# A change to a kernel

A Trainium2 kernel in raw Bass. Each change is traced through the code before it is run; then its result is given, and at the end why.

## The reference

~~~python
import numpy as np
import jax
import jax.numpy as jnp
def _softmax(x, axis=-1):
    return jax.nn.softmax(x, axis=axis)
def _gelu(x):
    return jax.nn.gelu(x, approximate=True)
def _silu(x):
    return jax.nn.silu(x)
def _sigmoid(x):
    return jax.nn.sigmoid(x)
def _layernorm(x, axis=-1, eps=1e-05):
    m = jnp.mean(x, axis=axis, keepdims=True)
    v = jnp.var(x, axis=axis, keepdims=True)
    return (x - m) / jnp.sqrt(v + eps)
def _scatter_add(tgt, idx, src, axis=0):
    return tgt.at[idx].add(src)
def _segment_sum(src, seg, n):
    return jax.ops.segment_sum(src, seg, n)
kernel_name = 'mk_metaformer_d1_conv_nhwc768_r4_6bacf0'
def setup_inputs(seed: int=0):
    np.random.seed(seed)
    _w = jnp.asarray
    def _rec_inputs():
        import jax
        import jax.numpy as jnp
        _gk = jax.random.key(seed)
        x = -0.0005963 + 1.001 * jax.random.normal(jax.random.fold_in(_gk, 1), (4, 32, 32, 192), jnp.float32)
        return x
    x = _rec_inputs()
    def _L0_conv_setup():
        import jax, jax.numpy as jnp
        import numpy as np
        B, H, W, DIM, HEADS = (4, 32, 32, 192, 12)
        HD = DIM // HEADS
        key = jax.random.key(seed)
        ks = jax.random.split(key, 5)
        return {'x': jax.random.normal(ks[0], (B, H, W, DIM), jnp.float32), 'qkv_w': jax.random.normal(ks[1], (3 * DIM, DIM), jnp.float32) * 0.02, 'qkv_b': jnp.zeros((3 * DIM,), jnp.float32), 'proj_w': jax.random.normal(ks[2], (DIM, DIM), jnp.float32) * 0.02, 'proj_b': jnp.zeros((DIM,), jnp.float32), 'rel_pos_h': jax.random.normal(ks[3], (2 * H - 1, HD), jnp.float32) * 0.02, 'rel_pos_w': jax.random.normal(ks[4], (2 * W - 1, HD), jnp.float32) * 0.02}
    _L0_conv_all = _L0_conv_setup()
    _L0_conv_in = {k: v for k, v in _L0_conv_all.items() if k in ('qkv_w', 'qkv_b', 'proj_w', 'proj_b', 'rel_pos_h', 'rel_pos_w')}
    del _L0_conv_all
    def _L0_ffn_setup():
        import jax, jax.numpy as jnp
        import numpy as np
        NUM_EXPERT = 8
        TOP_K = 1
        key = jax.random.key(seed)
        ks = jax.random.split(key, 6)
        B, S, D, E, F = (8, 512, 192, 8, 469)
        scale = 0.02
        return {'x': jax.random.normal(ks[0], (B, S, D), dtype=jnp.float32), 'Wg': jax.random.normal(ks[1], (E, D), dtype=jnp.float32) * scale, 'bg': jnp.zeros((E,), dtype=jnp.float32), 'W1': jax.random.normal(ks[2], (E, F, D), dtype=jnp.float32) * scale, 'W2': jax.random.normal(ks[3], (E, F, D), dtype=jnp.float32) * scale, 'W3': jax.random.normal(ks[4], (E, D, F), dtype=jnp.float32) * scale}
    _L0_ffn_all = _L0_ffn_setup()
    _L0_ffn_in = {k: v for k, v in _L0_ffn_all.items() if k in ('Wg', 'bg', 'W1', 'W2', 'W3')}
    del _L0_ffn_all
    return {'x': x, 'L0_conv_qkv_w': _L0_conv_in['qkv_w'], 'L0_conv_qkv_b': _L0_conv_in['qkv_b'], 'L0_conv_proj_w': _L0_conv_in['proj_w'], 'L0_conv_proj_b': _L0_conv_in['proj_b'], 'L0_conv_rel_pos_h': _L0_conv_in['rel_pos_h'], 'L0_conv_rel_pos_w': _L0_conv_in['rel_pos_w'], 'L0_ffn_Wg': _L0_ffn_in['Wg'], 'L0_ffn_bg': _L0_ffn_in['bg'], 'L0_ffn_W1': _L0_ffn_in['W1'], 'L0_ffn_W2': _L0_ffn_in['W2'], 'L0_ffn_W3': _L0_ffn_in['W3']}
def reference(x, L0_conv_qkv_w, L0_conv_qkv_b, L0_conv_proj_w, L0_conv_proj_b, L0_conv_rel_pos_h, L0_conv_rel_pos_w, L0_ffn_Wg, L0_ffn_bg, L0_ffn_W1, L0_ffn_W2, L0_ffn_W3):
    import jax
    import jax.numpy as jnp
    def _L0_conv_ref(x, qkv_w, qkv_b, proj_w, proj_b, rel_pos_h, rel_pos_w):
        import jax, jax.numpy as jnp
        import numpy as np
        B, H, W, DIM, HEADS = (4, 32, 32, 192, 12)
        HD = DIM // HEADS
        b, h, w, dim = x.shape
        heads = HEADS
        hd = dim // heads
        n = h * w
        scale = hd ** (-0.5)
        xf = x.reshape(b, n, dim)
        qkv = xf @ qkv_w.T + qkv_b
        qkv = qkv.reshape(b, n, 3, heads, hd)
        qkv = jnp.transpose(qkv, (2, 0, 3, 1, 4)).reshape(3, b * heads, n, hd)
        q, k, v = (qkv[0], qkv[1], qkv[2])
        idx_h = jnp.arange(h)[:, None] - jnp.arange(h)[None, :] + (h - 1)
        idx_w = jnp.arange(w)[:, None] - jnp.arange(w)[None, :] + (w - 1)
        Rh = rel_pos_h[idx_h]
        Rw = rel_pos_w[idx_w]
        r_q = q.reshape(b * heads, h, w, hd)
        rel_h = jnp.einsum('bhwc,hkc->bhwk', r_q, Rh)
        rel_w = jnp.einsum('bhwc,wkc->bhwk', r_q, Rw)
        bias = (rel_h[:, :, :, :, None] + rel_w[:, :, :, None, :]).reshape(b * heads, n, n)
        attn = jax.nn.softmax(jnp.einsum('bnd,bmd->bnm', q * scale, k) + bias, axis=-1)
        out = jnp.einsum('bnm,bmd->bnd', attn, v)
        out = out.reshape(b, heads, n, hd).transpose(0, 2, 1, 3).reshape(b, n, dim)
        out = out @ proj_w.T + proj_b
        return out.reshape(b, h, w, dim)
    def _L0_ffn_ref(x, Wg, bg, W1, W2, W3):
        import jax, jax.numpy as jnp
        import numpy as np
        NUM_EXPERT = 8
        TOP_K = 1
        B, S, D = x.shape
        E = Wg.shape[0]
        xf = x.reshape(B * S, D)
        gate = xf @ Wg.T + bg
        vals, idx = jax.lax.top_k(gate, TOP_K)
        probs = jax.nn.softmax(vals, axis=-1)
        dispatch = jnp.sum(jax.nn.one_hot(idx, E, dtype=x.dtype) * probs[..., None], axis=1)
        h = jax.nn.silu(jnp.einsum('td,efd->tef', xf, W1)) * jnp.einsum('td,efd->tef', xf, W2)
        out = jnp.einsum('tef,edf,te->td', h, W3, dispatch)
        return out.reshape(B, S, D)
    def _gn(v, G=32, eps=1e-05):
        B_, H_, W_, C_ = v.shape
        g = v.reshape(B_, H_, W_, G, C_ // G)
        m = jnp.mean(g, axis=(1, 2, 4), keepdims=True)
        s = jnp.var(g, axis=(1, 2, 4), keepdims=True)
        return ((g - m) / jnp.sqrt(s + eps)).reshape(v.shape)
    def _ln_c(v, eps=1e-06):
        m = jnp.mean(v, axis=-1, keepdims=True)
        s = jnp.var(v, axis=-1, keepdims=True)
        return (v - m) / jnp.sqrt(s + eps)
    def _ln_t(v, eps=1e-05):
        m = jnp.mean(v, axis=-1, keepdims=True)
        s = jnp.var(v, axis=-1, keepdims=True)
        return (v - m) / jnp.sqrt(s + eps)
    def _to_tokens(v):
        B_, H_, W_, C_ = v.shape
        return v.reshape(B_, H_ * W_, C_)
    def _from_tokens(t, like):
        return t.reshape(like.shape)
    x = x + _L0_conv_ref(_ln_c(x), L0_conv_qkv_w, L0_conv_qkv_b, L0_conv_proj_w, L0_conv_proj_b, L0_conv_rel_pos_h, L0_conv_rel_pos_w)
    t = _to_tokens(x)
    t = t + _L0_ffn_ref(_ln_t(t), L0_ffn_Wg, L0_ffn_bg, L0_ffn_W1, L0_ffn_W2, L0_ffn_W3)
    x = _from_tokens(t, x)
    return x
_drawn_inputs = setup_inputs
def setup_inputs(seed=0):
    import zlib
    import numpy as np
    out = dict(_drawn_inputs(seed))
    spreads = {'L0_conv_qkv_b': (0.0, 0.326), 'L0_conv_proj_b': (0.0, 0.1), 'L0_ffn_bg': (0.0, 0.79)}
    factors = {'L0_conv_qkv_w': 8.0,
     'L0_conv_rel_pos_h': 8.0,
     'L0_conv_rel_pos_w': 8.0,
     'L0_ffn_Wg': 3.602,
     'L0_ffn_W1': 3.376,
     'L0_ffn_W2': 3.343,
     'L0_ffn_W3': 3.348}
    for name, (base, spread) in spreads.items():
        noise = np.random.default_rng([zlib.crc32(name.encode()), seed]).standard_normal(out[name].shape)
        drawn = base * np.exp(spread * noise) if base else spread * noise
        out[name] = jnp.asarray(drawn.astype(out[name].dtype))
    for name, factor in factors.items():
        out[name] = (out[name] * factor).astype(out[name].dtype)
    return out
~~~

## The kernel

This version passes the check below. Parts that the changes do not touch are left out, as marked.

~~~python
from contextlib import ExitStack
import concourse.bass as bass
from concourse import mybir
F32 = mybir.dt.float32
F16 = mybir.dt.float16
I32 = mybir.dt.int32
U32 = mybir.dt.uint32
ALU = mybir.AluOpType
ACT = mybir.ActivationFunctionType
AX = mybir.AxisListType.X
P = 128
B, H, W, D = 4, 32, 32, 192
HEADS, HD = 12, 16
N = H * W
T = B * N
TT = T // P
C = D // 2
BH = B * HEADS
HALF = 512
STEPS = T // HALF
TPS = HALF // P
# ... lines 22 to 28 left out
class Step:
    def __init__(self, n, group, slot, total, known):
        self.n, self.group, self.slot, self.total, self.known = n, group, slot, total, known
    def before(self, k):
        return not self.known or self.n >= k
    def after(self, k):
        return not self.known or self.n + k < self.total
def steps(engine, total, unroll, body):
    groups = total // unroll
    for j in range(unroll):
        body(Step(j, 0, j, total, True))
    if groups > 2:
        with engine.Fori(1, groups - 1) as g:
            for j in range(unroll):
                body(Step(unroll * g + j, g, j, total, False))
    for n in range(max(unroll, unroll * (groups - 1)), total):
        body(Step(n, n // unroll, n % unroll, total, True))
# ... lines 46 to 49 left out
def project(nc, g):
# ... lines 51 to 58 left out
    with ExitStack() as ctx:
        sb = lambda name, shape, dt=F32: ctx.enter_context(nc.sbuf_tensor(name, shape, dt))
        sem = lambda name: ctx.enter_context(nc.semaphore(name))
# ... lines 62 to 65 left out
        ones = sb("ones_rows", [P, HALF], F16)
# ... lines 67 to 70 left out
        xn = sb("xn", [P, 2, TPS, D])
        xt = [sb("xt_hi_top", [P, 2, HALF], F16), sb("xt_lo_top", [P, 2, HALF], F16), sb("xt_tail", [P, 2, HALF], F16)]
        k_hi, k_lo = sb("k_hi", [P, 2, 2, HALF], F16), sb("k_lo", [P, 2, 2, HALF], F16)
# ... lines 74 to 80 stand in the diff
        x_loaded = [sem(f"x_loaded{c}") for c in range(len(X_CHUNKS))]
        w_loaded, bias_loaded, ident_loaded, table_loaded = sem("w_loaded"), sem("bias_loaded"), sem("ident_loaded"), sem("table_loaded")
# ... lines 83 to 89 stand in the diff
        v_ready, v_copied = sem("v_ready"), sem("v_copied")
        q_stored = sem("q_stored")
        k_stored = [sem(f"k_stored{j}") for j in range(2)]
        rel_ready, rel_hi_done, rel_lo_done = sem("rel_ready"), sem("rel_hi_done"), sem("rel_lo_done")
        rel_stored = g.rel_stored
        def parts(m):
# ... lines 96 to 165 left out
        def _(pool):
# ... lines 167 to 184 left out
            nc.gpsimd.tensor_tensor(table_lo[:], table[:], table_hi[:], ALU.subtract).then_inc(table_chain, 1)
            pool.wait_ge(table_chain, 2)
            for h in range(GH):
                for dst, of in ((t_hi, table_hi), (t_lo, table_lo)):
                    nc.gpsimd.tensor_scalar(dst[:, :, :, h], of[:].rearrange("p (a s) -> p a s", a=2), head_mask[:, h:h + 1], None,
                                            ALU.mult).then_inc(blocks_ready, 1)
# ... lines 191 to 198 stand in the diff
        @block.vector
        def _(dve):
            def statistics(tiles):
                for t in tiles:
# ... lines 203 to 335 left out
            def transposes(n):
                j = n % 2
                if n == 0:
                    pe.wait_ge(xn_first, TPS)
                else:
                    pe.wait_ge(xn_next, TPS * n)
                    pe.wait_ge(xt_lo_ready, 2 * n)
                for i in range(TPS):
                    last = nc.tensor.transpose(ps[:, T_PS, i * P:(i + 1) * P], xn[:, j, i, 0:P], g.ident[:])
                last.then_inc(xt_ps_ready, 1)
                for i in range(TPS):
                    last = nc.tensor.transpose(ps[0:64, T_PS + 1, i * P:(i + 1) * P], xn[:, j, i, P:D], g.ident[:])
                last.then_inc(xt_ps_ready, 1)
# ... lines 349 to 406 left out
    for at, src in ((0, k_hi), (K_LO, k_lo), (LOWER, k_hi)):
# ... lines 408 to 410 left out
        for at, src in ((0, (q_hi, q_lo)[i]), (LOWER, (q_lo, q_hi)[i])):
            sp.dma_start(q[at:at + HD, 2 * i:2 * i + 2, :], copies(src, 2)).then_inc(inc, 16)
def load_positions(sp, g, head, slot):
    q, inc = g.q_side[slot], g.loaded[slot]
    for i in range(2):
        quarters = slice(2 * i, 2 * i + 2)
        for part in range(2):
            at = LOWER if part != i else 0
            rows, cols = (g.rel_split[axis, part, :, head, slot, :].rearrange("(a r) n -> r a n", a=2) for axis in range(2))
# ... lines 420 to 426 left out
def attention(nc, g):
    SLOTS = B
# ... lines 429 to 433 left out
    BANKS = 3
    MAX_AT, TURNED_AT, TURN = 8, 13, 2 * KT + 2
    HIGH = HD + 2 * HS
    with ExitStack() as ctx:
        sb = lambda name, shape, dt=F32: ctx.enter_context(nc.sbuf_tensor(name, shape, dt))
        sem = lambda name: ctx.enter_context(nc.semaphore(name))
        q_side, k_side, loaded, consts_loaded = g.q_side, g.k_side, g.loaded, g.att_consts_loaded
        values = [sb(f"values{j}", [P, KT, 2 * HD]) for j in range(SLOTS)]
        probs = sb("probs", [P, RING, HALF])
# ... lines 443 to 449 stand in the diff
        ring_ps = [ctx.enter_context(nc.psum_tensor(f"ring_ps{i}", [P, HALF], F32)) for i in range(BANKS)]
        out_ps = ctx.enter_context(nc.psum_tensor("out_ps", [P, QN], F32))
# ... lines 452 to 454 left out
        max_loaded = [sem(f"max_loaded{j}") for j in range(SLOTS)]
        values_ready = sem("values_ready")
        raw_ready, tile_max = sem("raw_ready"), sem("tile_max")
        max_repeated, max_t_ready, max_copied = sem("max_repeated"), sem("max_t_ready"), sem("max_copied")
# ... lines 459 to 464 stand in the diff
        def slot(s, ahead=0):
            return (s.slot + ahead) % SLOTS
        def head(s, ahead=0):
            return s.group + (s.slot + ahead) // SLOTS
        block = ctx.enter_context(nc.Block())
        @block.sync
        def _(sp):
# ... lines 472 to 478 left out
            def step(s):
                if s.after(3):
                    if s.before(1):
                        sp.wait_ge(scores_ready, 16 * s.n)
                    load_products(sp, g, head(s, 3), slot(s, 3))
                if s.after(1):
                    store_max(s.n + 1, slot(s, 1))
                if s.after(3):
                    load_positions(sp, g, head(s, 3), slot(s, 3))
            steps(sp, BH, SLOTS, step)
        @block.gpsimd
        def _(pool):
# ... lines 491 to 501 left out
            def step(s):
                if s.before(4):
                    pool.wait_ge(group_done, PAIR_TILES * (s.n - SLOTS + 1))
# ... lines 505 to 511 stand in the diff
            pe.wait_ge(ident_cast, 1)
            def raw_scores(n, j, t, reused):
                if reused:
                    pe.wait_ge(tile_max, KT * n + t - 1)
                for quarter in (0, 2, 1, 3):
                    at = quarter // 2 * LOWER
                    keys = slice(quarter * QN, (quarter + 1) * QN)
                    last = nc.tensor.matmul(max_ps[t % 2][:, keys], q_side[j][at:at + HIGH, quarter, t * P:(t + 1) * P],
                                            k_side[j][at:at + HIGH, keys], start=True, stop=True, skip_group_check=True, tile_position=(at, 0))
                last.then_inc(raw_ready, 1)
            def bank_free(s, at):
                at, back = at - BANKS, 0
                while True:
                    if at < 0:
                        at, back = at + TURN, 1
# ... lines 527 to 615 left out
            def step(s):
                for u in range(PAIR_TILES):
                    for i in range(GROUP):
                        k = GROUP * u + i
                        if i == 0 and (s.before(1) or u >= 2):
                            act.wait_ge(group_done, PAIR_TILES * s.n + u - 1)
                        act.wait_ge(scores_ready, 2 * KT * s.n + k + 1)
                        nc.scalar.activation(probs[:, u % 2 * GROUP + i, :], ring_ps[turn_of(k) % BANKS][:], ACT.Exp).then_inc(exp_done, 1)
                        if u == 0 and i == 3 and s.before(1):
                            copy_out(s.n - 1, s.before(2))
                        if k + 1 == MAX_AT and s.after(1):
                            copy_max(s.n + 1, slot(s, 1), head(s, -1) + 1 if s.before(1) else None)
# ... lines 628 to 630 left out
        def _(dve):
# ... lines 632 to 649 left out
            def step(s):
                for u in range(PAIR_TILES):
                    for i in range(2):
                        if u == 0 and s.after(1):
                            take_max(s.n + 1, slot(s, 1), 6 + i, False)
                        if u >= 1 and s.after(2):
                            take_max(s.n + 2, slot(s, 2), 2 * (u - 1) + i, u == 1 and i == 0)
                    if u == 2 and s.before(1):
                        normalize(s.n - 1, head(s, -1) + slot(s, -1) * HEADS, s.before(2))
            steps(dve, BH, SLOTS, step)
            normalize(BH - 1, HEADS - 1 + (B - 1) * HEADS, True)
FT = 128
EXPERTS, F = 8, 469
FC = 118
CHUNKS = [(c * FC, min(FC, F - c * FC)) for c in range(-(-F // FC))]
FFN_TILES = T // FT + EXPERTS - 1
# ... lines 666 to 673 stand in the diff
        sb = lambda name, shape, dt=F32: ctx.enter_context(nc.sbuf_tensor(name, shape, dt))
        sem = lambda name: ctx.enter_context(nc.semaphore(name))
        w = [sb("proj_w_top", [C, D]), sb("proj_w_bottom", [C + 1, D])]
        wg = [sb("gate_w_top", [C, EXPERTS]), sb("gate_w_bottom", [C + 1, EXPERTS])]
        att = sb("att", [P, 2, TPS, D])
        at = [sb("at_top", [C, 2, HALF]), sb("at_bottom", [C + 1, 2, HALF])]
        stats = sb("stats2", [P, TT, 6])
# ... lines 681 to 686 stand in the diff
        g_ps = [psum(f"gate_ps{i}", [P, TPS * EXPERTS]) for i in range(2)]
        tables_loaded, experts_loaded = sem("tables_loaded"), sem("experts_loaded")
        loaded, ones_set, att_ready = sem("gate_loaded"), sem("gate_ones"), sem("att_ready")
        at_ps_ready, at_ready, proj_ready, x1_ready = sem("at_ps_ready"), sem("at_ready"), sem("proj_ready"), sem("x1_ready")
# ... lines 691 to 696 stand in the diff
        def _(sp):
            sp.dma_start(w[0][:], g.proj_wt[0:C, :]).then_inc(loaded, 16)
            sp.dma_start(w[1][0:C, :], g.proj_wt[C:D, :]).then_inc(loaded, 16)
            sp.dma_start(w[1][C:C + 1, :], g.proj_b).then_inc(loaded, 16)
            sp.dma_start(wg[0][:], g.gate_wt[0:C, :]).then_inc(loaded, 16)
            sp.dma_start(wg[1][0:C, :], g.gate_wt[C:D, :]).then_inc(loaded, 16)
            sp.dma_start(wg[1][C:C + 1, :], g.gate_b).then_inc(loaded, 16)
            for name in ROUTE_TABLES:
                sp.dma_start(g.route_tables[name][:], g.route_dram[name]).then_inc(tables_loaded, 16)
# ... lines 706 to 729 stand in the diff
            pe.wait_ge(ones_set, 1)
            def transposes(src, slot, ready):
                for c in range(2):
                    for i in range(TPS):
                        last = nc.tensor.transpose(t_ps[c][:, i * P:(i + 1) * P], src[:, slot, i, c * C:(c + 1) * C], g.ident[:])
                    last.then_inc(ready, 1)
            pe.wait_ge(att_ready, 1)
            transposes(att, 0, at_ps_ready)
            def project_out(s):
# ... lines 739 to 744 left out
                for i in range(TPS):
                    for c in range(2):
                        last = nc.tensor.matmul(p_ps[2 * s.slot + i // 2][:, i % 2 * D:(i % 2 + 1) * D],
# ... lines 748 to 767 left out
        def _(act):
            def gather_heads(n, head_group, slot, reused):
                if reused:
                    act.wait_ge(at_ps_ready, 2 * n - 2)
                src = g.att_sb[:, bass.ds(head_group * HEADS, HEADS), slot * TPS:(slot + 1) * TPS, :]
# ... lines 773 to 775 left out
            def copy_at(s):
                if s.after(1):
                    gather_heads(s.n + 1, s.group + s.slot, 1 - s.slot, s.before(1))
                for c in range(2):
# ... lines 780 to 782 left out
                    nc.scalar.activation(at[c][0:C, s.slot, :], t_ps[c][:], ACT.Copy).then_inc(at_ready, 1)
# ... lines 784 to 786 left out
            def copy_gates(n, slot):
# ... lines 788 to 793 stand in the diff
                        act.wait_ge(gate_ready, s.n - 1)
                    else:
                        act.wait_ge(proj_ready, 2 * STEPS)
                    nc.scalar.activation(at[c][0:C, s.slot, :], t_ps[c][:], ACT.Copy).then_inc(tt_ready, 1)
# ... lines 798 to 802 left out
        def _(dve):
            def residual(s):
# ... lines 805 to 809 left out
                for i in range(TPS):
                    dve.wait_ge(x1_ready, 2 * s.n + i // 2 + 1)
                    t = TPS * s.n + i
                    nc.vector.bn_stats(stats[:, t, :], g.x_sb[:, t, :]).then_inc(stats_done, 1)
# ... lines 814 to 816 left out
            dve.wait_ge(shift_done, 1)
# ... lines 818 to 839 stand in the diff
    tt, stt = nc.vector.tensor_tensor, nc.vector.scalar_tensor_tensor
    tt(tmp, stats[:, :, 1], stats[:, :, 4], ALU.subtract).then_inc(chain, 1)
    tt(mean, stats[:, :, 1], stats[:, :, 4], ALU.add).then_inc(chain, 1)
    stt(var, stats[:, :, 2], eps * D, stats[:, :, 5], ALU.add, ALU.add).then_inc(chain, 1)
# ... lines 844 to 858 left out
ROUTE_TABLES = {"tri": [P, P], "ones": [P, P], "expert": [P, EXPERTS, TT], "run": [P, EXPERTS, TT], "fills": [P, EXPERTS, T // FT],
                "tile_no": [P, FFN_TILES, EXPERTS], "group_no": [P, TT, SG], "lane_no": [P, P], "tile": [P, TT], "lane_of": [P, 1]}
def route(nc, g):
    E = EXPERTS
    FULL = T // FT
    LT = 8
    with ExitStack() as ctx:
        sb = lambda name, shape, dt=F32: ctx.enter_context(nc.sbuf_tensor(name, shape, dt))
        sem = lambda name: ctx.enter_context(nc.semaphore(name))
        tri, ones, expert, run, fills, tile_no, group_no, lane_no, tile, lane_of = (g.route_tables[name] for name in ROUTE_TABLES)
        best, which, hot, cand = sb("best", [P, TT]), sb("which", [P, TT]), sb("hot", [P, E, TT], F16), sb("cand", [P, TT, E])
        total, upto, place = sb("total", [P, E, TT]), sb("upto", [P, E, TT]), sb("place", [P, E, TT])
        over, tiles, ends, before = sb("over", [P, E, FULL]), sb("tiles", [P, E]), sb("ends", [P, E]), sb("before_", [P, E])
        passed, experts_f, slot_f, slot = sb("passed", [P, FFN_TILES, E]), sb("experts_f", [P, FFN_TILES]), sb("slot_f", [P, TT]), sb("slot", [P, TT], I32)
        group_i, group, lane = sb("group_i", [P, TT], I32), sb("group", [P, TT]), sb("lane", [P, TT])
# ... lines 874 to 877 left out
        found_ps = ctx.enter_context(nc.psum_tensor("found_ps", [P, HALF], F32))
# ... lines 879 to 898 left out
        def _(dve):
# ... lines 900 to 935 left out
            for c in range(TT // LT):
                some = slice(c * LT, (c + 1) * LT)
# ... lines 938 to 948 left out
def experts(nc, g):
    with ExitStack() as ctx:
# ... lines 951 to 968 stand in the diff
        y_ready, y_added = sem("y_ready"), sem("y_added")
        turn, numbered, out_numbered = sem("turn"), sem("numbered"), sem("out_numbered")
        y_stored = [sem(f"y_stored{j}") for j in range(S)]
# ... lines 972 to 974 left out
        def _(pool):
# ... lines 976 to 984 left out
            def step(s):
                j = s.slot
                if s.after(S - 1):
                    fetch(s.n + S - 1, (j - 1) % S)
                if s.before(S):
                    pool.wait_ge(y_stored[j], 16 * s.group)
                    pool.sem_inc(turn, 1)
                nc.gpsimd.tensor_copy(out_numbers[:, j:j + 1], g.slot_token[:, bass.ds(s.n, 1)]).then_inc(out_numbered, 1)
                pool.wait_ge(out_numbered, s.n + 1)
                pool.wait_ge(y_added, s.n + 1)
                pool.sem_inc(turn, 1)
                pool.indirect_dma_start(g.out_rows, bass.IndirectOffsetOnAxis(ap=out_numbers[:, j:j + 1], axis=0),
                                        y[:, j, :], None, bounds_check=last_row, oob_is_err=False).then_inc(y_stored[j], 16)
            steps(pool, N_T, S, step)
            for j in range(S):
                pool.wait_ge(y_stored[j], 16 * ((N_T - j + S - 1) // S))
        @block.tensor
        def _(pe):
            def transposes(n, group, j, reused):
# ... lines 1004 to 1030 stand in the diff
            transposes(0, 0, 0, False)
# ... lines 1032 to 1046 stand in the diff
        def _(act):
# ... lines 1048 to 1074 stand in the diff
            def add_residual(n, j, stores):
# ... lines 1076 to 1101 stand in the diff
    import numpy as np
# ... lines 1103 to 1108 left out
def constants():
    import numpy as np
    f = np.float32
    E = EXPERTS
# ... lines 1113 to 1128 left out
def build(nc, ins, out):
# ... lines 1130 to 1134 left out
    g.proj_wt, g.proj_b, g.gate_wt, g.gate_b = ins["proj_wt"], ins["proj_b"], ins["gate_wt"], ins["gate_b"]
    g.w1_t, g.w2_t, g.w3_t = ins["w1_t"], ins["w2_t"], ins["w3_t"]
# ... lines 1137 to 1143 stand in the diff
        g.ident = sb("ident_sb", [P, P])
        g.x_sb = sb("x_sb", [P, TT, D])
        g.att_sb = sb("att_sb", [P, BH, KT, HD])
# ... lines 1147 to 1154 stand in the diff
            g.q_side = [sb(f"q_side{j}", [ROWS, 4, N], F16) for j in range(B)]
            g.k_side = [sb(f"k_side{j}", [ROWS, N], F16) for j in range(B)]
            g.loaded = [attention_ctx.enter_context(nc.semaphore(f"loaded{j}")) for j in range(B)]
            g.att_consts_loaded = attention_ctx.enter_context(nc.semaphore("att_consts_loaded"))
            g.rel_stored = [[attention_ctx.enter_context(nc.semaphore(f"rel_{part}_stored{j}")) for j in range(2)] for part in ("hi", "lo")]
# ... lines 1160 to 1166 stand in the diff
        experts(nc, g)
def kernel(x, L0_conv_qkv_w, L0_conv_qkv_b, L0_conv_proj_w, L0_conv_proj_b, L0_conv_rel_pos_h, L0_conv_rel_pos_w,
# ... lines 1169 to 1190 left out
~~~

## The check

Each version is built for the chip and then run in the instruction-level simulator with its race detector on. The run must end, and the outputs must be finite and agree with the reference within bounds. A version can fail by a data race, a semaphore race, a deadlock, NaN or inf, wrong values, a read of memory that it has not written, or a refusal by the build. The simulator fills memory that was never written with NaN and refuses most reads of bytes that still belong to an earlier tile. The race detector takes semaphore waits and drains, with what follows from them, as order. Queue order serves between TensorE's matmuls and transposes, except in the row-tile case below; on another engine it does not order a compute instruction's write after an earlier compute instruction's read, whatever the distance. It also counts as data races, when nothing orders them, two engines on one PSUM bank and 32-partition quadrant, reads included; two matmuls from different row tiles of one tiling mode into one bank and quadrant; and two Pool instructions in which different Q7 cores both read or both write the same 16 partitions, the cores being counted from each operand's start partition. A wait on an engine's compute instruction covers its earlier compute instructions. Most reads of SBUF or PSUM bytes last written under another tensor's name are refused, padding included.

## Change 1, to the kernel above

~~~diff
--- before.py
+++ after.py
@@ -74,7 +74,8 @@
         table, table_hi, table_lo = sb("table", [P, 2 * R]), sb("table_hi", [P, 2 * R], F16), sb("table_lo", [P, 2 * R])
         head_mask = sb("head_mask", [P, GH])
         t_hi, t_lo = sb("table_blocks_hi", [P, 2, R, GH], F16), sb("table_blocks_lo", [P, 2, R, GH], F16)
-        rel = [[sb(f"rel_{part}{j}", [P, B, N], F16) for j in range(2)] for part in ("hi", "lo")]
+        rel_tiles = g.weights[:, 0:2 * B * N].bitcast(F16).rearrange("p (t b n) -> p t b n", t=4, b=B)
+        rel = [[rel_tiles[:, 2 * part + j] for j in range(2)] for part in range(2)]
         stack = g.att_sb[:].rearrange("p n t d -> p (n t d)").bitcast(F16).rearrange("p (g n) -> p g n", g=GROUPS)
         ps = ctx.enter_context(nc.psum_tensor("project_ps", [P, 8, HALF], F32))
         T_PS, QK_PS, V_PS = 0, 2, 5
@@ -83,7 +84,7 @@
         stats_done, chain, root, root_done = sem("stats_done"), sem("att_chain"), sem("att_root"), sem("att_root_done")
         warm_set, shift_done, w_hi_done, w_split = sem("warm_set"), sem("shift_done"), sem("w_hi_done"), sem("w_split")
         bias_cleared, bias_hi_done, bias_split, v_sb_ones = sem("bias_cleared"), sem("bias_hi_done"), sem("bias_split"), sem("v_sb_ones")
-        ones_set, rows_zeroed = sem("ones_set"), sem("rows_zeroed")
+        ones_set = sem("ones_set")
         table_chain, blocks_ready = sem("table_chain"), sem("blocks_ready")
         xn_first, xn_next, xt_ps_ready, xt_hi_ready, xt_lo_ready = sem("xn_first"), sem("xn_next"), sem("xt_ps_ready"), sem("xt_hi_ready"), sem("xt_lo_ready")
         qk_ready, hi_done, lo_done = sem("qk_ready"), sem("hi_done"), sem("lo_done")
@@ -191,8 +192,6 @@
                 if 3 + h < STEPS:
                     normalize(3 + h)
             normalize(STEPS - 1)
-            nc.gpsimd.memset(g.slot_rows[:], 0.0).then_inc(rows_zeroed, 1)
-            pool.wait_ge(rows_zeroed, 1)
             for j in range(B):
                 pool.dma_start(g.k_side[j][HD:K_LO, :], g.key_rows_dram[0:2 * HS, :]).then_inc(g.att_consts_loaded, 16)
                 pool.dma_start(g.k_side[j][LOWER + HD:ROWS, :], g.key_rows_dram[2 * HS:, :]).then_inc(g.att_consts_loaded, 16)
@@ -443,7 +442,7 @@
         neg_max = sb("neg_max", [P, 2, KT], F16)
         max_copies = sb("max_copies", [P, 2, QUARTERS, KT], F16)
         max_rows = sb("max_rows", [QUARTERS * KT, 2, P], F16)
-        ident16 = sb("ident16", [P, P], F16)
+        ident16 = g.ident16
         out_t = sb("out_t", [P, QN])
         recip = sb("recip", [P, KT])
         max_ps = [ctx.enter_context(nc.psum_tensor(f"max_ps{i}", [P, N], F32)) for i in range(2)]
@@ -459,6 +458,7 @@
         scores_ready, exp_done, group_done = sem("scores_ready"), sem("exp_done"), sem("group_done")
         out_copied, turned = sem("out_copied"), sem("out_turned")
         recip_done, att_done, turn = sem("recip_done"), sem("att_done"), sem("max_turn")
+        tails_loaded, tops_loaded, split = sem("tails_loaded"), sem("tops_loaded"), sem("weights_split")
         def turn_of(k):
             at = k + (k >= MAX_AT)
             return at + (at >= TURNED_AT)
@@ -505,7 +505,43 @@
                 nc.gpsimd.tensor_copy(values[slot(s)][:, :, 0:VW], g.v_sb[:, head(s) + slot(s) * HEADS]).then_inc(values_ready, 1)
                 if s.after(1):
                     repeat_max(s.n + 1, slot(s, 1), s.before(1))
-            steps(pool, BH, SLOTS, step)
+            done = [0]
+            def split_step(instruction):
+                done[0] += 1
+                instruction.then_inc(split, 1)
+                pool.wait_ge(split, done[0])
+            def split_tail(c):
+                whole = g.weights[:, c * FP:c * FP + F]
+                split_step(nc.gpsimd.tensor_copy(g.w_tail[:, c, 0:F], whole))
+                split_step(nc.gpsimd.tensor_tensor(g.w_tail[TAIL:2 * TAIL, c, 0:F], whole[TAIL:2 * TAIL, :], g.w_tail[TAIL:2 * TAIL, c, 0:F], ALU.subtract))
+            def split_top(c):
+                whole = g.weights[:, (c + 1) * FP:(c + 1) * FP + F]
+                split_step(nc.gpsimd.tensor_copy(g.w_top[:, c, 0, 0:F], whole))
+                split_step(nc.gpsimd.tensor_tensor(g.w_top[:, c, 1, 0:F], whole, g.w_top[:, c, 0, 0:F], ALU.subtract))
+            by_channel = [w.rearrange("e k f -> k e f") for w in (g.w1_t, g.w2_t)]
+            TAILS_FROM, TOPS_FROM = 3, 24
+            for part in range(2):
+                for j in range(2):
+                    pool.wait_ge(g.rel_stored[part][j], 16 * (HEADS // 4))
+            staged = lambda first: g.weights[:, first * FP:(first + 2 * EXPERTS) * FP].rearrange("p (e h f) -> p h e f", h=2, f=FP)[:, :, :, 0:F]
+            for h in range(2):
+                for half in range(2):
+                    pool.dma_start(staged(0)[half * TAIL:(half + 1) * TAIL, h], by_channel[h][P:D]).then_inc(tails_loaded, 16)
+            for n in range(BH):
+                step(Step(n, n // SLOTS, n % SLOTS, BH, True))
+                if n == TAILS_FROM:
+                    pool.wait_ge(tails_loaded, 64)
+                if TAILS_FROM <= n < TAILS_FROM + 2 * EXPERTS:
+                    split_tail(n - TAILS_FROM)
+                if n == TAILS_FROM + 2 * EXPERTS:
+                    for h in range(2):
+                        pool.dma_start(staged(1)[:, h], by_channel[h][0:P]).then_inc(tops_loaded, 16)
+                if n == TOPS_FROM:
+                    pool.wait_ge(tops_loaded, 32)
+                if TOPS_FROM <= n < TOPS_FROM + 2 * EXPERTS:
+                    split_top(n - TOPS_FROM)
+            split_step(nc.gpsimd.memset(g.w_top[:, :, :, F:FP], 0.0))
+            split_step(nc.gpsimd.memset(g.w_tail[:, :, F:FP], 0.0))
         @block.tensor
         def _(pe):
             pe.wait_ge(consts_loaded, 16 * 2 * SLOTS)
@@ -666,8 +702,10 @@
 SLOTS_ALL = FFN_TILES * FT
 SG = SLOTS_ALL // P
 TAIL = D - P
-AT_TAIL, AT_X = D, D + TAIL
-ROW = AT_X + D
+FP = 472
+ROW_PART = 2 * P
+AT_X = 2 * ROW_PART
+ROW = AT_X + 2 * D
 S = 3
 def gate(nc, g):
     with ExitStack() as ctx:
@@ -681,6 +719,7 @@
         mean, shift = sb("mean2", [P, TT]), sb("shift2", [P, TT])
         var, rstd, tmp = sb("var2", [P, TT]), sb("rstd2", [P, TT]), sb("tmp2", [P, TT])
         tn = sb("tn", [P, 2, TPS, D])
+        parts = sb("tn_parts", [P, 2, TPS, 2, ROW_PART], F16)
         psum = lambda name, shape: ctx.enter_context(nc.psum_tensor(name, shape, F32))
         t_ps = [psum(f"at_ps{c}", [C, HALF]) for c in range(2)]
         p_ps = [psum(f"proj_ps{i}", [P, HALF]) for i in range(4)]
@@ -691,6 +730,7 @@
         stats_done, chain = sem("stats2_done"), sem("ffn_chain")
         root, root_done, shift_done, tn_ready = sem("root"), sem("root_done"), sem("shift2_done"), sem("tn_ready")
         x1_stored, tn_stored = [[sem(f"{what}_stored{j}") for j in range(2)] for what in ("x1", "tn")]
+        tn_hi_done, tn_lo_done, tails_doubled, rows_zeroed = sem("tn_hi_done"), sem("tn_lo_done"), sem("tails_doubled"), sem("rows_zeroed")
         tt_ps_ready, tt_ready, gate_ready, gate_copied = sem("tt_ps_ready"), sem("tt_ready"), sem("gate_ready"), sem("gate_copied")
         block = ctx.enter_context(nc.Block())
         @block.sync
@@ -706,24 +746,32 @@
             def store_residual(s):
                 sp.wait_ge(x1_ready, 2 * s.n + 2)
                 tiles = bass.ds(TPS * s.n, TPS)
-                sp.dma_start(g.token_tiles[:, tiles, AT_X:ROW], g.x_sb[:, tiles, :]).then_inc(x1_stored[s.slot], 16)
+                sp.dma_start(g.token_tiles[:, tiles, AT_X:ROW], g.x_sb[:, tiles, :].bitcast(F16)).then_inc(x1_stored[s.slot], 16)
             steps(sp, STEPS, 2, store_residual)
             def store_normalized(s):
-                sp.wait_ge(tn_ready, TPS * s.n + TPS)
-                rows = g.token_tiles[:, bass.ds(TPS * s.n, TPS), :]
-                sp.dma_start(rows[:, :, 0:D], tn[:, s.slot]).then_inc(tn_stored[s.slot], 16)
-                sp.dma_start(rows[:, :, AT_TAIL:AT_X], tn[:, s.slot, :, P:D]).then_inc(tn_stored[s.slot], 16)
+                sp.wait_ge(tails_doubled, s.n + 1)
+                sp.dma_start(g.token_tiles[:, bass.ds(TPS * s.n, TPS), 0:AT_X],
+                             parts[:, s.slot].rearrange("p t q d -> p t (q d)")).then_inc(tn_stored[s.slot], 16)
             steps(sp, STEPS, 2, store_normalized)
             for j in range(2):
                 sp.wait_ge(x1_stored[j], 16 * (STEPS // 2))
-                sp.wait_ge(tn_stored[j], 32 * (STEPS // 2))
+                sp.wait_ge(tn_stored[j], 16 * (STEPS // 2))
             sp.wait_ge(tables_loaded, 16 * len(ROUTE_TABLES))
         @block.gpsimd
         def _(pool):
             nc.gpsimd.memset(at[1][C:C + 1, :, :], 1.0).then_inc(ones_set, 1)
             pool.wait_ge(ones_set, 1)
+            nc.gpsimd.memset(g.slot_rows[:], 0.0).then_inc(rows_zeroed, 1)
+            pool.wait_ge(rows_zeroed, 1)
             pool.wait_ge(loaded, 96)
             load_experts(pool, g, experts_loaded)
+            def double_tails(s):
+                pool.wait_ge(tn_hi_done, s.n + 1)
+                pool.wait_ge(tn_lo_done, s.n + 1)
+                nc.gpsimd.tensor_copy(parts[:, s.slot, :, :, D:ROW_PART], parts[:, s.slot, :, :, P:D]).then_inc(tails_doubled, 1)
+            for n in range(STEPS):
+                double_tails(Step(n, n // 2, n % 2, STEPS, True))
+            pool.wait_ge(experts_loaded, 16 * (EXPERTS + 1))
         @block.tensor
         def _(pe):
             pe.wait_ge(loaded, 96)
@@ -788,6 +836,10 @@
                 act.wait_ge(gate_ready, n + 1)
                 nc.scalar.activation(g.gates[:, bass.ds(TPS * n, TPS), :], g_ps[slot][:], ACT.Copy).then_inc(gate_copied, 1)
             def copy_tt(s):
+                act.wait_ge(tn_ready, TPS * s.n + TPS)
+                if s.before(2):
+                    act.wait_ge(tn_stored[s.slot], 16 * s.group)
+                nc.scalar.activation(parts[:, s.slot, :, 0, 0:D], tn[:, s.slot], ACT.Copy).then_inc(tn_hi_done, 1)
                 for c in range(2):
                     act.wait_ge(tt_ps_ready, 2 * s.n + c + 1)
                     if s.before(2):
@@ -818,22 +870,19 @@
             def normalize(s):
                 if s.before(2):
                     dve.wait_ge(tt_ps_ready, 2 * s.n - 2)
-                    dve.wait_ge(tn_stored[s.slot], 32 * s.group)
+                    dve.wait_ge(tn_stored[s.slot], 16 * s.group)
                 for i in range(TPS):
                     t = TPS * s.n + i
                     nc.vector.tensor_scalar(tn[:, s.slot, i, :], g.x_sb[:, t, :], rstd[:, bass.ds(t, 1)], shift[:, bass.ds(t, 1)],
                                             ALU.mult, ALU.add).then_inc(tn_ready, 1)
+                dve.wait_ge(tn_hi_done, s.n + 1)
+                nc.vector.tensor_tensor(parts[:, s.slot, :, 1, 0:D], tn[:, s.slot], parts[:, s.slot, :, 0, 0:D], ALU.subtract).then_inc(tn_lo_done, 1)
             steps(dve, STEPS, 2, normalize)
 def load_experts(pool, g, loaded):
     NC, full = len(CHUNKS), (len(CHUNKS) - 1) * FC
-    for h, src in enumerate((g.w1_t, g.w2_t)):
-        by_channel = src.rearrange("e k f -> k e f")
-        pool.dma_start(g.w_top[:, :, h, :], by_channel[0:P]).then_inc(loaded, 16)
-        pool.dma_start(g.w_tail[h * TAIL:(h + 1) * TAIL, :, :], by_channel[P:D]).then_inc(loaded, 16)
     for e in range(EXPERTS):
         pool.dma_start(g.w3[:, e, 0:NC - 1, :], g.w3_t[e, 0:full, :].rearrange("(c k) d -> k c d", k=FC)).then_inc(loaded, 16)
     pool.dma_start(g.w3[0:F - full, :, NC - 1, :], g.w3_t[:, full:F, :].rearrange("e k d -> k e d")).then_inc(loaded, 16)
-    pool.wait_ge(loaded, 16 * (4 + EXPERTS + 1))
 def inverse_root(nc, dve, stats, mean, var, rstd, shift, tmp, eps, chain, root, root_done, shift_done, tiles=slice(0, TT), calls=0):
     LINKS = 7
     stats, mean, var, rstd, shift, tmp = stats[:, tiles, :], mean[:, tiles], var[:, tiles], rstd[:, tiles], shift[:, tiles], tmp[:, tiles]
@@ -951,18 +1000,19 @@
         sb = lambda name, shape, dt=F32: ctx.enter_context(nc.sbuf_tensor(name, shape, dt))
         sem = lambda name: ctx.enter_context(nc.semaphore(name))
         NC = len(CHUNKS)
-        w_top, w_tail, w3 = sb("w_top", [P, S, 2, F]), sb("w_tail", [P, S, F]), sb("w3", [FC, S, NC, D])
+        w_top, w_tail = sb("w_top", [P, S, 2, 2, FP], F16), sb("w_tail", [P, S, 2, FP], F16)
+        w3 = sb("w3", [FC, S, NC, D])
         rows = g.slot_rows
         numbers, out_numbers = sb("numbers", [P, S], U32), sb("out_numbers", [P, S], U32)
-        tt = sb("slot_t", [P, S, 2 * FT])
-        act_sb = sb("silu", [FC, 2, FT])
+        tt = sb("slot_t", [P, S, 4, FT], F16)
+        act_sb = sb("silu", [FC, S, NC, FT])
         hid = sb("hidden", [FC, S, NC, FT])
         y = sb("y", [P, S, D])
-        psum = lambda name, shape: ctx.enter_context(nc.psum_tensor(name, shape, F32))
-        t_ps = psum("slot_ps", [P, 2 * FT])
-        h_ps = [[psum(f"hid{h}_ps{i}", [FC, HALF]) for h in range(2)] for i in range(3)]
+        psum = lambda name, shape, dt=F32: ctx.enter_context(nc.psum_tensor(name, shape, dt))
+        t_ps = psum("slot_ps", [P, 2 * HALF], F16)
+        h_ps = [[psum(f"hid{h}_ps{i}", [FC, HALF]) for h in range(2)] for i in range(S)]
         y_ps = psum("y_ps", [P, HALF])
-        top_taken, tail_taken = sem("top_taken"), sem("tail_taken")
+        top_taken, tail_taken, w3_taken = sem("top_taken"), sem("tail_taken"), sem("w3_taken")
         rows_loaded = [sem(f"rows_loaded{j}") for j in range(S)]
         t_ready, t_copied = sem("slot_t_ready"), sem("slot_t_copied")
         h_ready, silu_done, hid_done = sem("h_ready"), sem("silu_done"), sem("hid_done")
@@ -1004,27 +1054,25 @@
                 pe.wait_ge(rows_loaded[j], 16 * (group + 1))
                 if reused:
                     pe.wait_ge(t_copied, n)
-                for c in range(2):
-                    last = nc.tensor.transpose(t_ps[:, c * FT:(c + 1) * FT], rows[:, j, c * P:(c + 1) * P], g.ident[:])
+                for c in range(4):
+                    last = nc.tensor.transpose(t_ps[:, c * FT:(c + 1) * FT], rows[:, j, c * P:(c + 1) * P], g.ident16[:])
                 last.then_inc(t_ready, 1)
-            def hidden(s, k):
-                j = s.slot
-                at, size = CHUNKS[k]
-                if s.before(1) or k >= 3:
-                    pe.wait_ge(hid_done, NC * s.n + k - 2)
-                out = h_ps[(j + k) % 3]
-                for h in range(2):
-                    nc.tensor.matmul(out[h][0:size, 0:FT], w_top[:, j, h, at:at + size], tt[:, j, 0:FT], start=True, stop=False)
-                for h in range(2):
-                    half = slice(h * TAIL, (h + 1) * TAIL)
-                    last = nc.tensor.matmul(out[h][0:size, 0:FT], w_tail[half, j, at:at + size], tt[half, j, FT:2 * FT],
-                                            start=False, stop=True, tile_position=(h * TAIL, 0))
+            def hidden(j, h):
+                hi_top, hi_tail, lo_top, lo_tail = (tt[:, j, c, :] for c in range(4))
+                for k in range(NC):
+                    some = slice(k * FC, (k + 1) * FC)
+                    out = h_ps[j][h][:, k * FT:(k + 1) * FT]
+                    nc.tensor.matmul(out, w_top[:, j, h, 0, some], hi_top, start=True, stop=False, skip_group_check=True)
+                    nc.tensor.matmul(out, w_top[:, j, h, 0, some], lo_top, start=False, stop=False, skip_group_check=True)
+                    nc.tensor.matmul(out, w_top[:, j, h, 1, some], hi_top, start=False, stop=False, skip_group_check=True)
+                    nc.tensor.matmul(out, w_tail[:, j, h, some], hi_tail, start=False, stop=False, skip_group_check=True)
+                    last = nc.tensor.matmul(out, w_tail[:, j, h, some], lo_tail, start=False, stop=True, skip_group_check=True)
                 last.then_inc(h_ready, 1)
             def output(n, j, reused):
+                pe.wait_ge(hid_done, n + 1)
+                pe.wait_ge(w3_taken, 2 * n + 2)
                 if reused:
                     pe.wait_ge(y_added, n)
-                for k, (at, size) in enumerate(CHUNKS):
-                    pe.wait_ge(hid_done, NC * n + k + 1)
                 for k, (at, size) in enumerate(CHUNKS):
                     last = nc.tensor.matmul(y_ps[:, 0:D], hid[0:size, j, k, :], w3[0:size, j, k, :], start=(k == 0), stop=(k == NC - 1))
                 last.then_inc(y_ready, 1)
@@ -1032,15 +1080,16 @@
             def step(s):
                 j = s.slot
                 pe.wait_ge(top_taken, s.n + 1)
-                pe.wait_ge(tail_taken, 3 * s.n + 3)
+                pe.wait_ge(tail_taken, s.n + 1)
                 pe.wait_ge(t_copied, s.n + 1)
-                hidden(s, 0)
+                if s.before(S):
+                    pe.wait_ge(hid_done, s.n - S + 1)
+                hidden(j, 0)
+                if s.after(1):
+                    transposes(s.n + 1, s.group + (j + 1) // S, (j + 1) % S, True)
+                hidden(j, 1)
                 if s.before(1):
                     output(s.n - 1, (j - 1) % S, s.before(2))
-                for k in range(1, NC):
-                    hidden(s, k)
-                    if k == 1 and s.after(1):
-                        transposes(s.n + 1, s.group + (j + 1) // S, (j + 1) % S, True)
             steps(pe, N_T, S, step)
             output(N_T - 1, (N_T - 1) % S, True)
         @block.scalar
@@ -1048,27 +1097,16 @@
             def copy_t(n, j, reused):
                 act.wait_ge(t_ready, n + 1)
                 if reused:
-                    act.wait_ge(h_ready, NC * (n - S + 1))
-                nc.scalar.activation(tt[:, j, :], t_ps[:], ACT.Copy).then_inc(t_copied, 1)
-            def take_top(n, j, reused):
-                e = act.value_load(g.tile_expert[0:1, bass.ds(n, 1)], min_val=0, max_val=EXPERTS - 1)
-                if reused:
-                    act.wait_ge(h_ready, NC * (n - S + 1))
-                nc.scalar.activation(w_top[:, j].rearrange("p h f -> p (h f)"), g.w_top[:, bass.ds(e, 1)].rearrange("p e h f -> p (e h f)"),
-                                     ACT.Copy).then_inc(top_taken, 1)
-            take_top(0, 0, False)
+                    act.wait_ge(h_ready, 2 * (n - S + 1))
+                nc.scalar.activation(tt[:, j].rearrange("p c t -> p (c t)"), t_ps[:, 0:4 * FT], ACT.Copy).then_inc(t_copied, 1)
             copy_t(0, 0, False)
-            take_top(1, 1, False)
             def step(s):
-                for k, (at, size) in enumerate(CHUNKS):
-                    act.wait_ge(h_ready, NC * s.n + k + 1)
-                    if s.before(1) or k >= 2:
-                        act.wait_ge(hid_done, NC * s.n + k - 1)
-                    nc.scalar.activation(act_sb[0:size, k % 2, :], h_ps[(s.slot + k) % 3][0][0:size, 0:FT], ACT.Silu).then_inc(silu_done, 1)
-                    if k == 1 and s.after(1):
-                        copy_t(s.n + 1, (s.slot + 1) % S, s.before(2))
-                if s.after(2):
-                    take_top(s.n + 2, (s.slot + 2) % S, s.before(1))
+                act.wait_ge(h_ready, 2 * s.n + 1)
+                if s.before(S):
+                    act.wait_ge(hid_done, s.n - S + 1)
+                nc.scalar.activation(act_sb[:, s.slot].rearrange("p k t -> p (k t)"), h_ps[s.slot][0][:], ACT.Silu).then_inc(silu_done, 1)
+                if s.after(1):
+                    copy_t(s.n + 1, (s.slot + 1) % S, s.before(2))
             steps(act, N_T, S, step)
         @block.vector
         def _(dve):
@@ -1076,26 +1114,37 @@
                 dve.wait_ge(y_ready, n + 1)
                 if stores is not None:
                     dve.wait_ge(y_stored[j], 16 * stores)
-                nc.vector.tensor_tensor(y[:, j], y_ps[:, 0:D], rows[:, j, AT_X:ROW], ALU.add).then_inc(y_added, 1)
-            def take_tail(n, j):
-                e = dve.value_load(g.tile_expert[0:1, bass.ds(n, 1)], min_val=0, max_val=EXPERTS - 1)
+                nc.vector.tensor_tensor(y[:, j], y_ps[:, 0:D], rows[:, j, AT_X:ROW].bitcast(F32), ALU.add).then_inc(y_added, 1)
+            tops = g.w_top.rearrange("p (e h) q f -> p e (h q f)", h=2)
+            tails = g.w_tail.rearrange("p (e h) f -> p e (h f)", h=2)
+            def take_hidden(e, j):
+                nc.vector.tensor_copy(w_top[:, j:j + 1].rearrange("p s h q f -> p s (h q f)"), tops[:, bass.ds(e, 1), :]).then_inc(top_taken, 1)
+                nc.vector.tensor_copy(w_tail[:, j:j + 1].rearrange("p s h f -> p s (h f)"), tails[:, bass.ds(e, 1), :]).then_inc(tail_taken, 1)
+            def take_output(e, j):
                 left = F - (NC - 1) * FC
-                nc.vector.tensor_copy(w_tail[:, j:j + 1, :], g.w_tail[:, bass.ds(e, 1), :]).then_inc(tail_taken, 1)
-                nc.vector.tensor_copy(w3[:, j:j + 1, 0:NC - 1, :], g.w3[:, bass.ds(e, 1), 0:NC - 1, :]).then_inc(tail_taken, 1)
-                nc.vector.tensor_copy(w3[0:left, j:j + 1, NC - 1, :], g.w3[0:left, bass.ds(e, 1), NC - 1, :]).then_inc(tail_taken, 1)
-            take_tail(0, 0)
-            take_tail(1, 1)
+                nc.vector.tensor_copy(w3[:, j:j + 1, 0:NC - 1, :], g.w3[:, bass.ds(e, 1), 0:NC - 1, :]).then_inc(w3_taken, 1)
+                nc.vector.tensor_copy(w3[0:left, j:j + 1, NC - 1, :], g.w3[0:left, bass.ds(e, 1), NC - 1, :]).then_inc(w3_taken, 1)
+            expert_of = lambda n: dve.value_load(g.tile_expert[0:1, bass.ds(n, 1)], min_val=0, max_val=EXPERTS - 1)
+            for n in range(2):
+                e = expert_of(n)
+                take_hidden(e, n)
+                take_output(e, n)
             def step(s):
-                for k, (at, size) in enumerate(CHUNKS):
-                    dve.wait_ge(silu_done, NC * s.n + k + 1)
-                    if s.before(S):
-                        dve.wait_ge(y_ready, s.n - S + 1)
-                    nc.vector.tensor_tensor(hid[0:size, s.slot, k, :], h_ps[(s.slot + k) % 3][1][0:size, 0:FT], act_sb[0:size, k % 2, :], ALU.mult).then_inc(hid_done, 1)
-                    if k == 0 and s.before(1):
-                        back = (s.slot - 1) % S
-                        add_residual(s.n - 1, back, (s.group - (s.slot == 0)) if s.before(S + 1) else None)
+                two = (s.slot + 2) % S
                 if s.after(2):
-                    take_tail(s.n + 2, (s.slot + 2) % S)
+                    e = expert_of(s.n + 2)
+                    take_hidden(e, two)
+                dve.wait_ge(silu_done, s.n + 1)
+                dve.wait_ge(h_ready, 2 * s.n + 2)
+                if s.before(S):
+                    dve.wait_ge(y_ready, s.n - S + 1)
+                nc.vector.tensor_tensor(hid[:, s.slot].rearrange("p k t -> p (k t)"), h_ps[s.slot][1][:],
+                                        act_sb[:, s.slot].rearrange("p k t -> p (k t)"), ALU.mult).then_inc(hid_done, 1)
+                if s.before(1):
+                    back = (s.slot - 1) % S
+                    add_residual(s.n - 1, back, (s.group - (s.slot == 0)) if s.before(S + 1) else None)
+                if s.after(2):
+                    take_output(e, two)
             steps(dve, N_T, S, step)
             add_residual(N_T - 1, (N_T - 1) % S, (N_T - 1) // S)
 def key_rows():
@@ -1137,7 +1186,7 @@
     g.out_rows = out
     g.qk_split = nc.dram_tensor("qk_split", [2, 2, B * D, N], F16, kind="Internal").ap()
     g.rel_split = nc.dram_tensor("rel_split", [2, 2, H, HEADS, B, N], F16, kind="Internal").ap()
-    g.token_rows = nc.dram_tensor("token_rows", [T, ROW], F32, kind="Internal").ap()
+    g.token_rows = nc.dram_tensor("token_rows", [T, ROW], F16, kind="Internal").ap()
     g.token_tiles = g.token_rows.rearrange("(t p) d -> p t d", p=P)
     with ExitStack() as ctx:
         sb = lambda name, shape, dt=F32: ctx.enter_context(nc.sbuf_tensor(name, shape, dt))
@@ -1147,8 +1196,11 @@
         g.gates = sb("gates_sb", [P, TT, EXPERTS])
         g.tile_expert = sb("tile_expert", [P, FFN_TILES], I32)
         g.slot_token = sb("slot_token", [P, FFN_TILES], U32)
-        g.slot_rows = sb("slot_rows", [P, S, ROW])
-        g.route_tables = {name: sb(name + "_sb", shape, F16 if name in ("tri", "ones") else F32) for name, shape in ROUTE_TABLES.items()}
+        g.ident16 = sb("ident16", [P, P], F16)
+        TOPS = (2 * EXPERTS + 1) * FP
+        g.weights = sb("expert_weights", [P, TOPS + EXPERTS * FP])
+        g.w_top = g.weights[:, 0:2 * EXPERTS * FP].bitcast(F16).rearrange("p (c q f) -> p c q f", q=2, f=FP)
+        g.w_tail = g.weights[:, TOPS:].bitcast(F16).rearrange("p (c f) -> p c f", f=FP)
         with ExitStack() as attention_ctx:
             sb = lambda name, shape, dt=F32: attention_ctx.enter_context(nc.sbuf_tensor(name, shape, dt))
             g.v_sb = sb("v_sb", [P, BH, KT, VW])
@@ -1160,7 +1212,8 @@
             project(nc, g)
             attention(nc, g)
         sb = lambda name, shape, dt=F32: ctx.enter_context(nc.sbuf_tensor(name, shape, dt))
-        g.w_top, g.w_tail = sb("w_top_all", [P, EXPERTS, 2, F]), sb("w_tail_all", [P, EXPERTS, F])
+        g.slot_rows = sb("slot_rows", [P, S, ROW], F16)
+        g.route_tables = {name: sb(name + "_sb", shape, F16 if name in ("tri", "ones") else F32) for name, shape in ROUTE_TABLES.items()}
         g.w3 = sb("w3_all", [FC, EXPERTS, len(CHUNKS), D])
         gate(nc, g)
         route(nc, g)
~~~

### Trace

1. The hunks, in order.
- `project`: `rel` becomes four F16 views over `g.weights[:, 0:2 * B * N]`. `rows_zeroed` and the `slot_rows` memset leave this phase.
- `attention`: `ident16` becomes `g.ident16`. Pool gets `tails_loaded`, `tops_loaded`, `split`, an unrolled loop, and the fp32-to-two-F16 weight split.
- `gate`: F16 `parts`, rows of ROW = 2·256 + 384 = 896 F16 elements, `tn_hi_done`, `tn_lo_done`, `tails_doubled`; `tn_stored` counts 16 per store; the `slot_rows` memset arrives; w1/w2 loads leave `load_experts`.
- `experts`: F16 weights and `tt`, one bank per (slot, h), F16 `t_ps`, weight copies all on Vector, new `w3_taken`.
- `build`: `weights` allocated outside; `slot_rows` and route tables allocated after attention.

2. Space. `g.weights` is 17·472 + 8·472 = 11800 fp32 = 47200 B. The outer tensors come to about 98.5 KB with `x_sb` and `att_sb` at 24576 each. `q_side` adds 32768 and `k_side` 8192; `values` 4096. VW and RING are not printed, so no exact total exists. Project loses 32768 (`rel`), 5376 (`slot_rows`) and about 10 KB of tables, so it barely changes. In PSUM the experts use 6 + 1 + 1 = 8 banks, and `t_ps` of 1024 F16 is 2 KiB.

3. Weight layout. Can the in-place split destroy unread data? `rel` takes fp32 columns 0..8191. `staged(0)` takes 0..7551. `w_tail` starts at 8024, so it overlaps `rel` in 8024..8191; this is written only after the `g.rel_stored` waits of 16·3. Two axes by three groups of four heads over two buffers make three stores each, which agrees; the store lines themselves are left out.
`split_top(c)` reads from (c+1)·472 and writes c·472..(c+1)·472−1, the preceding block. For c=0 it reads 472 on and writes 0..471; for c=15 it reads 7552..8020 and writes 7080..7551. No unread block is hit, and `staged(1)` ends at 8024, below the tails. All views carry the one name `expert_weights`.

4. Order of the split. Tails run at n=3..18 after `tails_loaded` 64 (four DMAs). At n=19 the tops DMAs overwrite columns already consumed, since each `split_step` waits its own count. Tops run at n=24..39 after 32 (two DMAs). The Pool operation starting at partition 64 changes the core mapping: does it meet a neighbour? The copy ahead of it is waited through `pool.wait_ge(split, done[0])`, which covers earlier Pool work, and it is itself waited before the next step. Columns 469..471 are zeroed by the final two memsets, so FP-wide copies read written bytes.
Both tail halves get the same channels; rows 64..127 become the residue. All operands of that subtraction start at 64.

5. Pool unrolling. `Step(n, n // SLOTS, n % SLOTS, BH, True)` gives integer heads, as the peeled groups already did: n=5 gives slot 1, head 1. The new waits at the front concern only stores issued by the earlier phase, so no cycle with the attention engines arises from them.

6. `gate`, race on `parts` and `tn`. Step n=0: Vector writes `tn`, ACT waits `tn_ready` 4 and writes the high part, Vector waits `tn_hi_done` 1 and writes the low part, Pool waits both and copies 128..191 to 192..255, SP waits `tails_doubled` 1 and stores.
At n=2, ACT waits `tn_stored[0]` 16, Vector waits the same before rewriting `tn`. The low subtraction of n=0 read `tn` on Vector itself, where queue order does not protect the rewrite. The store's completion follows that subtraction through `tn_lo_done`, then `tails_doubled`, so the wait on 16 orders it. The Pool rewrite at n=2 follows ACT's wait through `tn_hi_done`. At n=7, group 3 requires 48, which the stores of n=1, 3, 5 supply.
Deadlock? High part n needs the store of n−2, which needs only work of n−2; Pool reaches `double_tails` without waiting for the expert loads, because that wait moved to the end of its block.

7. Rows. The layout is high top, high tail twice, low top, low tail twice; four 128-column transposes give `hi_top, hi_tail, lo_top, lo_tail` as unpacked. The residual is 384 F16 at offset 512 and is read back by `.bitcast(F32)` as 192 values at a 4-byte multiple. `store_residual` bitcasts after a register-held `bass.ds`; sizes agree at 384, but the builder's handling is not printed. `slot_rows` is memset under its new allocation before gathers.

8. `hidden`. k·118 up to 472 matches FP, and 4·128 fills one 512-column bank. Each chunk's `start=True` clears the bank's bits; is a partial sum lost? The Trainium skill's PSUM page says bits, not data, are cleared; each chunk finishes its five matmuls before the next starts, so completed data remains. Padding rows yield zero. All five use K=128, so the former row tiles are gone. F16 transposes write F16 in aligned pairs.

9. Removed waits in `experts`. PE at tile n ≥ 3 waits `hid_done` n−2, which covers the last reads of both banks of that slot. ACT rewrites `tt` after `h_ready` 2(n−2), exactly tile n−3's second increment. `act_sb` is reused after `hid_done` n−2.
Vector's `take_hidden` at step n fills the slot of n−1 with no wait printed just before it. Does this race with PE? Step n−1 already waited `h_ready` 2(n−1)+2, the end of tile n−1's hidden matmuls. `take_output` at the end of step n follows `add_residual(n−1)`, which waited `y_ready` n. Both close.

10. Progress. For n=1: `t_copied` 2 comes from ACT step 0 after PE's transposes between `hidden(0,0)` and `hidden(0,1)`. `output(0)` needs `hid_done` 1 and `w3_taken` 2, filled by the prologue. Vector step 1 waits `y_ready` 1 only after its product. At n=38 nothing further is taken, counts end at 39, 39 and 78, and the final `output` waits 39 and 78.

11. Precision. Weights near 0.07 have residues near 3e-5, subnormal in F16 with spacing about 6e-8; the error is around 1e-6 relative. Only the low-by-low top product is dropped.

12. No fault was found. The riskiest access is the overlay of expert weights on `rel`, closed by the `rel_stored` waits and per-instruction `split` waits. Residual doubt lies with the bitcast after dynamic slicing and the unprinted space total; the forecast is a pass.

Verdict before the run: it passes the check (chance of passing: 80 in 100).

### Result

The version produced NaN or inf.

~~~text
NonfiniteError: x_sb has 3062 nan elements, 1.5574137369791665%
~~~

## Trying a fix

The percentage puts the checked operand at 196608 elements: 128 partitions by TPS = 4 tiles by 384, the exact size of `g.x_sb[:, tiles, :].bitcast(F16)` in `store_residual`. As fp32 it has 98304 values. Each low half is arbitrary mantissa bits, and about 1 in 32 has all five F16 exponent bits set: 98304 / 32 = 3072, close to 3062. So no residual need be bad; the F16 bitcast brought in by the change makes finite fp32 values look non-finite. The same bits would then be moved as F16 by the row gather into `slot_rows`, likely through `g.token_rows`. A repair can move the mixed row as fp32. A pair of finite F16 values never forms an fp32 NaN or inf, since its upper half would have to be non-finite. Hence `token_rows` and `slot_rows` become fp32, 256 + 192 words, and only `parts` and the transposes' reads are bitcast.

~~~diff
--- before.py
+++ after.py
@@ -705,6 +705,6 @@
 FP = 472
 ROW_PART = 2 * P
-AT_X = 2 * ROW_PART
-ROW = AT_X + 2 * D
+AT_X = ROW_PART
+ROW = AT_X + D
 S = 3
 def gate(nc, g):
@@ -747,10 +747,10 @@
                 sp.wait_ge(x1_ready, 2 * s.n + 2)
                 tiles = bass.ds(TPS * s.n, TPS)
-                sp.dma_start(g.token_tiles[:, tiles, AT_X:ROW], g.x_sb[:, tiles, :].bitcast(F16)).then_inc(x1_stored[s.slot], 16)
+                sp.dma_start(g.token_tiles[:, tiles, AT_X:ROW], g.x_sb[:, tiles, :]).then_inc(x1_stored[s.slot], 16)
             steps(sp, STEPS, 2, store_residual)
             def store_normalized(s):
                 sp.wait_ge(tails_doubled, s.n + 1)
                 sp.dma_start(g.token_tiles[:, bass.ds(TPS * s.n, TPS), 0:AT_X],
-                             parts[:, s.slot].rearrange("p t q d -> p t (q d)")).then_inc(tn_stored[s.slot], 16)
+                             parts[:, s.slot].rearrange("p t q d -> p t (q d)").bitcast(F32)).then_inc(tn_stored[s.slot], 16)
             steps(sp, STEPS, 2, store_normalized)
             for j in range(2):
@@ -1056,5 +1056,5 @@
                     pe.wait_ge(t_copied, n)
                 for c in range(4):
-                    last = nc.tensor.transpose(t_ps[:, c * FT:(c + 1) * FT], rows[:, j, c * P:(c + 1) * P], g.ident16[:])
+                    last = nc.tensor.transpose(t_ps[:, c * FT:(c + 1) * FT], rows[:, j, c * P // 2:(c + 1) * P // 2].bitcast(F16), g.ident16[:])
                 last.then_inc(t_ready, 1)
             def hidden(j, h):
@@ -1115,5 +1115,5 @@
                 if stores is not None:
                     dve.wait_ge(y_stored[j], 16 * stores)
-                nc.vector.tensor_tensor(y[:, j], y_ps[:, 0:D], rows[:, j, AT_X:ROW].bitcast(F32), ALU.add).then_inc(y_added, 1)
+                nc.vector.tensor_tensor(y[:, j], y_ps[:, 0:D], rows[:, j, AT_X:ROW], ALU.add).then_inc(y_added, 1)
             tops = g.w_top.rearrange("p (e h) q f -> p e (h q f)", h=2)
             tails = g.w_tail.rearrange("p (e h) f -> p e (h f)", h=2)
@@ -1187,5 +1187,5 @@
     g.qk_split = nc.dram_tensor("qk_split", [2, 2, B * D, N], F16, kind="Internal").ap()
     g.rel_split = nc.dram_tensor("rel_split", [2, 2, H, HEADS, B, N], F16, kind="Internal").ap()
-    g.token_rows = nc.dram_tensor("token_rows", [T, ROW], F16, kind="Internal").ap()
+    g.token_rows = nc.dram_tensor("token_rows", [T, ROW], F32, kind="Internal").ap()
     g.token_tiles = g.token_rows.rearrange("(t p) d -> p t d", p=P)
     with ExitStack() as ctx:
@@ -1213,5 +1213,5 @@
             attention(nc, g)
         sb = lambda name, shape, dt=F32: ctx.enter_context(nc.sbuf_tensor(name, shape, dt))
-        g.slot_rows = sb("slot_rows", [P, S, ROW], F16)
+        g.slot_rows = sb("slot_rows", [P, S, ROW])
         g.route_tables = {name: sb(name + "_sb", shape, F16 if name in ("tri", "ones") else F32) for name, shape in ROUTE_TABLES.items()}
         g.w3 = sb("w3_all", [FC, EXPERTS, len(CHUNKS), D])
~~~

The row keeps its bytes: 448 fp32 words equal 896 F16 elements, so space and every semaphore count are unchanged. Both DMA stores and the gather see finite fp32, and each transpose reads 64 words as 128 F16 values. The left-out gather likely takes whole rows, as before the change. The remaining risk is a fault in the gate or experts phases that the early stop hid; the waits there recount correctly, so a pass is likely. Chance of passing: 83 in 100.

The patched version passed the check.

The pass confirms that carrying the rows as fp32 quiets the check; the patched version was not run on a chip. The same 1792 bytes per row travel in the same order, so the program does what it did before. Nothing is given up: no overlap, no wait, no part of the weight split. The gather's use of `g.token_rows` stands in left-out lines and was guessed. The pass does not show that the gather, left with F16 rows, would have failed.

## Why change 1 failed

The rule that decides comes from the message read with the tries' count: the simulator tests the source of a DMA for finite values in the dtype of its view. Before the change `token_rows` and `slot_rows` were fp32, so the residual was only ever tested as fp32.

Both sides of the failing store were F16, so nothing cast; the Trainium skill's DMA page gives plain copy as memcpy. A chip would likely be unharmed (not run).

The trace in hindsight. Step 7 went wrong. It quotes `.bitcast(F32)` on the way back and says of the store's view only that "sizes agree at 384" and that the builder's handling is not printed. It assumed that a view which preserves bytes is neutral, and asked of the builder rather than of the simulator, where the check lists "NaN or inf" as a failure of its own. The printed code showed that `x_sb` is fp32 by the default of `sb` and is stored as F16; that a DMA's source is tested, only the message tells.

Step 12 then kept "the bitcast after dynamic slicing" as a doubt about building, the wrong doubt about the right line.

The counts of steps 3 and 10 hold on recounting, among them 8192 and 8024 columns, 39 tiles and `w3_taken` at 78. The pass of the patched version shows no second fault.

To carry over. When a change moves fp32 data through a DMA under an F16 view, work out what its low halves mean as F16, because this simulator's finite check uses the view's dtype. Carrying finite F16 pairs as fp32 cannot trip that check.
